# Fifth table moved to on-chip one-hot lookup, with a reordered alpha, M and dense set-up around the lookup rounds

A Trainium2 kernel in raw Bass, reviewed for correctness before it was run.

## The reference

~~~python
import numpy as np
import jax
import jax.numpy as jnp
def _softmax(x, axis=-1):
    return jax.nn.softmax(x, axis=axis)
def _gelu(x):
    return jax.nn.gelu(x, approximate=True)
def _silu(x):
    return jax.nn.silu(x)
def _sigmoid(x):
    return jax.nn.sigmoid(x)
def _layernorm(x, axis=-1, eps=1e-05):
    m = jnp.mean(x, axis=axis, keepdims=True)
    v = jnp.var(x, axis=axis, keepdims=True)
    return (x - m) / jnp.sqrt(v + eps)
def _scatter_add(tgt, idx, src, axis=0):
    return tgt.at[idx].add(src)
def _segment_sum(src, seg, n):
    return jax.ops.segment_sum(src, seg, n)
kernel_name = 'mk_dlrm_tower_d1_rec_r8_1f5de7'
def setup_inputs(seed: int=0):
    np.random.seed(seed)
    _w = jnp.asarray
    def _rec_inputs():
        import jax
        import jax.numpy as jnp
        _tk = jax.random.key(seed)
        dense_ctx = jax.random.normal(jax.random.fold_in(_tk, 190), (2048, 16), jnp.float32)
        ids = jnp.stack([jax.random.randint(jax.random.fold_in(_tk, 200 + f), (2048,), 0, v, jnp.int32) for f, v in enumerate([125000, 1250, 125000, 1000, 12500, 125000, 1000, 1250, 125000, 1000, 12500, 1000, 12500, 1250, 1250, 1250])], axis=1)
        tbl_0 = 0.05 * jax.random.normal(jax.random.fold_in(_tk, 500 + 0), (125000, 16), jnp.float32)
        tbl_1 = 0.05 * jax.random.normal(jax.random.fold_in(_tk, 500 + 1), (1250, 16), jnp.float32)
        tbl_2 = 0.05 * jax.random.normal(jax.random.fold_in(_tk, 500 + 2), (125000, 16), jnp.float32)
        tbl_3 = 0.05 * jax.random.normal(jax.random.fold_in(_tk, 500 + 3), (1000, 16), jnp.float32)
        tbl_4 = 0.05 * jax.random.normal(jax.random.fold_in(_tk, 500 + 4), (12500, 16), jnp.float32)
        tbl_5 = 0.05 * jax.random.normal(jax.random.fold_in(_tk, 500 + 5), (125000, 16), jnp.float32)
        tbl_6 = 0.05 * jax.random.normal(jax.random.fold_in(_tk, 500 + 6), (1000, 16), jnp.float32)
        tbl_7 = 0.05 * jax.random.normal(jax.random.fold_in(_tk, 500 + 7), (1250, 16), jnp.float32)
        tbl_8 = 0.05 * jax.random.normal(jax.random.fold_in(_tk, 500 + 8), (125000, 16), jnp.float32)
        tbl_9 = 0.05 * jax.random.normal(jax.random.fold_in(_tk, 500 + 9), (1000, 16), jnp.float32)
        tbl_10 = 0.05 * jax.random.normal(jax.random.fold_in(_tk, 500 + 10), (12500, 16), jnp.float32)
        tbl_11 = 0.05 * jax.random.normal(jax.random.fold_in(_tk, 500 + 11), (1000, 16), jnp.float32)
        tbl_12 = 0.05 * jax.random.normal(jax.random.fold_in(_tk, 500 + 12), (12500, 16), jnp.float32)
        tbl_13 = 0.05 * jax.random.normal(jax.random.fold_in(_tk, 500 + 13), (1250, 16), jnp.float32)
        tbl_14 = 0.05 * jax.random.normal(jax.random.fold_in(_tk, 500 + 14), (1250, 16), jnp.float32)
        tbl_15 = 0.05 * jax.random.normal(jax.random.fold_in(_tk, 500 + 15), (1250, 16), jnp.float32)
        _rk = jax.random.fold_in(_tk, 7)
        r_x0 = -0.000233584 + 0.999828 * jax.random.normal(jax.random.fold_in(_rk, 101), (2048, 39, 16), jnp.float32)
        W_top1 = 0.0606339 * jax.random.normal(jax.random.fold_in(_tk, 801), (272, 512), jnp.float32)
        W_top2 = 0.0441942 * jax.random.normal(jax.random.fold_in(_tk, 802), (512, 256), jnp.float32)
        W_top3 = 0.0625 * jax.random.normal(jax.random.fold_in(_tk, 803), (256, 1), jnp.float32)
        b_top1 = jnp.zeros((512,), jnp.float32)
        b_top2 = jnp.zeros((256,), jnp.float32)
        return (dense_ctx, ids, tbl_0, tbl_1, tbl_2, tbl_3, tbl_4, tbl_5, tbl_6, tbl_7, tbl_8, tbl_9, tbl_10, tbl_11, tbl_12, tbl_13, tbl_14, tbl_15, r_x0, W_top1, b_top1, W_top2, b_top2, W_top3)
    dense_ctx, ids, tbl_0, tbl_1, tbl_2, tbl_3, tbl_4, tbl_5, tbl_6, tbl_7, tbl_8, tbl_9, tbl_10, tbl_11, tbl_12, tbl_13, tbl_14, tbl_15, r_x0, W_top1, b_top1, W_top2, b_top2, W_top3 = _rec_inputs()
    def _L0_rec_setup():
        import jax, jax.numpy as jnp
        import numpy as np
        B, S, F, D, K = (1024, 16, 39, 16, 16)
        key = jax.random.key(seed)
        k1, k2, k3, k4, k5 = jax.random.split(key, 5)
        xl = jax.random.normal(k1, (B, S, D), dtype=jnp.float32)
        x0 = jax.random.normal(k2, (B, F, D), dtype=jnp.float32)
        w = jnp.broadcast_to(jnp.eye(D, dtype=jnp.float32), (K, D, D)) + 0.02 * jax.random.normal(k3, (K, D, D), dtype=jnp.float32)
        alpha = jnp.ones((S * F, K), dtype=jnp.float32) + 0.02 * jax.random.normal(k4, (S * F, K), dtype=jnp.float32)
        hv = jnp.ones((K, D, 1), dtype=jnp.float32) + 0.02 * jax.random.normal(k5, (K, D, 1), dtype=jnp.float32)
        return {'xl': xl, 'x0': x0, 'w': w, 'alpha': alpha, 'hv': hv}
    _L0_rec_all = _L0_rec_setup()
    _L0_rec_in = {k: v for k, v in _L0_rec_all.items() if k in ('w', 'alpha', 'hv')}
    del _L0_rec_all
    return {'dense_ctx': dense_ctx, 'ids': ids, 'tbl_0': tbl_0, 'tbl_1': tbl_1, 'tbl_2': tbl_2, 'tbl_3': tbl_3, 'tbl_4': tbl_4, 'tbl_5': tbl_5, 'tbl_6': tbl_6, 'tbl_7': tbl_7, 'tbl_8': tbl_8, 'tbl_9': tbl_9, 'tbl_10': tbl_10, 'tbl_11': tbl_11, 'tbl_12': tbl_12, 'tbl_13': tbl_13, 'tbl_14': tbl_14, 'tbl_15': tbl_15, 'r_x0': r_x0, 'W_top1': W_top1, 'b_top1': b_top1, 'W_top2': W_top2, 'b_top2': b_top2, 'W_top3': W_top3, 'L0_rec_w': _L0_rec_in['w'], 'L0_rec_alpha': _L0_rec_in['alpha'], 'L0_rec_hv': _L0_rec_in['hv']}
def reference(dense_ctx, ids, tbl_0, tbl_1, tbl_2, tbl_3, tbl_4, tbl_5, tbl_6, tbl_7, tbl_8, tbl_9, tbl_10, tbl_11, tbl_12, tbl_13, tbl_14, tbl_15, r_x0, W_top1, b_top1, W_top2, b_top2, W_top3, L0_rec_w, L0_rec_alpha, L0_rec_hv):
    import jax
    import jax.numpy as jnp
    def _L0_rec_ref(xl, x0, w, alpha, hv):
        import jax, jax.numpy as jnp
        import numpy as np
        B, S, F, D, K = (1024, 16, 39, 16, 16)
        b, s, d = xl.shape
        f = x0.shape[1]
        A = jnp.repeat(x0, s, axis=1)
        Bm = jnp.repeat(xl, f, axis=2).reshape(b, s * f, d)
        out = jnp.einsum('bnh,bnd,nk,khd,kd->bkh', A, Bm, alpha, w, hv[..., 0])
        return out
    e = jnp.stack([tbl_0[ids[:, 0]], tbl_1[ids[:, 1]], tbl_2[ids[:, 2]], tbl_3[ids[:, 3]], tbl_4[ids[:, 4]], tbl_5[ids[:, 5]], tbl_6[ids[:, 6]], tbl_7[ids[:, 7]], tbl_8[ids[:, 8]], tbl_9[ids[:, 9]], tbl_10[ids[:, 10]], tbl_11[ids[:, 11]], tbl_12[ids[:, 12]], tbl_13[ids[:, 13]], tbl_14[ids[:, 14]], tbl_15[ids[:, 15]]], axis=1)
    z = _L0_rec_ref(e, r_x0, L0_rec_w, L0_rec_alpha, L0_rec_hv)
    z = z.reshape(z.shape[0], -1)
    h = jnp.concatenate([z, dense_ctx], axis=1)
    h = jnp.maximum(h @ W_top1 + b_top1, 0.0)
    h = jnp.maximum(h @ W_top2 + b_top2, 0.0)
    y = h @ W_top3
    return y
_drawn_inputs = setup_inputs
def setup_inputs(seed=0):
    import zlib
    import numpy as np
    out = dict(_drawn_inputs(seed))
    spreads = {'b_top1': (0.0, 0.1), 'b_top2': (0.0, 0.1)}
    factors = {}
    for name, (base, spread) in spreads.items():
        noise = np.random.default_rng([zlib.crc32(name.encode()), seed]).standard_normal(out[name].shape)
        drawn = base * np.exp(spread * noise) if base else spread * noise
        out[name] = jnp.asarray(drawn.astype(out[name].dtype))
    for name, factor in factors.items():
        out[name] = (out[name] * factor).astype(out[name].dtype)
    return out
~~~

## The kernel before

This version passed the check below.

Parts that the change does not touch are left out, as marked.

~~~python
from contextlib import ExitStack
import concourse.bass as bass
import numpy as np
from concourse import mybir
F32 = mybir.dt.float32
F32R = mybir.dt.float32r
F16 = mybir.dt.float16
BF16 = mybir.dt.bfloat16
I32 = mybir.dt.int32
ALU = mybir.AluOpType
ACT = mybir.ActivationFunctionType
P = 128
BATCH = 2048
TABLES = 16
F = 39
FP = 40
D = 16
K = 16
H = 16
EMB = TABLES * D
R = 8
FC = P // R
TB = 256
BT = TB // P
NT = BATCH // TB
HALF = 8
QUADS = 4
STEPS = 10
NPROD = 4
N1, N2 = 512, 256
PRODS = 10
USES = 4
CHUNK_A, CHUNK_B, CHUNK_C = range(3)
CHUNKS = [(CHUNK_C, 2 * FC, F - 2 * FC), (CHUNK_A, 0, FC), (CHUNK_B, FC, FC)]
KINDS = [(zt, CHUNK_C, None) for zt in range(2)]
KINDS += [(zt, chunk, odd) for chunk in (CHUNK_A, CHUNK_B) for zt in range(2) for odd in range(2)]
LAST_OF = [STEPS - 3, STEPS - 1]
MLP_AT = {0: [("L2 1", 2)], 2: [("L3", 2)], 3: [("L1 0", 1)], 4: [("L1 1", 1)], 5: [("L1 2", 1)], 6: [("L1 3", 1)],
          9: [("L2 0", 1)]}
MLP = ["L1 0", "L1 1", "L1 2", "L1 3", "L2 0", "L2 1", "L3"]
MLP_AT_LAST = {0: [("L2 1", 2)], 2: [("L3", 2)], 3: [(what, 1) for what in MLP[:4]], 5: [("L2 0", 1), ("L2 1", 1)],
               7: [("L3", 1)]}
LAG = 2
SMALL = [13, 14, 1, 15]
GATHERED = [i for i in range(TABLES) if i not in SMALL]
GATHERS = [[i for i in GATHERED if i <= 6], [i for i in GATHERED if 6 < i <= 13], [i for i in GATHERED if i > 13]]
ROWS = 125
TABLE_ROWS = [1000 if i in (3, 6, 9, 11) else 1250 for i in range(TABLES)]
CHUNKS_OF = [rows // 2 // ROWS for rows in TABLE_ROWS]
PARTS = 3
HB = BATCH // 2
ROUNDS = [(half, i) for half in range(2) for i in SMALL]
NR = len(ROUNDS)
HOTS_BEFORE = [sum(CHUNKS_OF[i] for _, i in ROUNDS[:r]) for r in range(NR + 1)]
AHEAD = 3
W_ROUND = NR - 4
CUT_ROUND, DENSE_ROUND = W_ROUND - 2, W_ROUND + 1
NIDS = 4
NHOT = 12
IDS_STEP = 5
TABLE_STEP = IDS_STEP + 2 * PARTS - 1
TABLES_STEP = TABLE_STEP + 2 * PARTS - 1
COMBINE_STEP = TABLES_STEP + 3
CUT_STEP = COMBINE_STEP + 4
DENSE_STEP = CUT_STEP + 2 * PARTS - 1 + 2
W1D_STEP = DENSE_STEP + 2 * PARTS - 1
WEIGHTS_STEP = W1D_STEP + 2
N_SMALL_LOADS = 5
N_WEIGHT_LOADS = 16 + 4
DENSE_PARTS = [0, 0, 0, 1, 1, 2]
W_PARTS = [0, 1, 2, 0, 1, 0]
# ... lines 72 to 74 left out
def feature_runs():
    def fits(f, m):
        return 256 * f // F >= m >= 0 and (256 * f + 255) // F < m + R <= EMB
    runs, f = [], 0
    while f < F:
# ... lines 80 to 91 left out
RUNS = feature_runs()
# ... lines 93 to 114 left out
def interaction_tower(nc, dense_ctx, ids, tables, x0, w_top1, b_top1, w_top2, b_top2, w_top3,
                      w, alpha, hv, consts, const_at, out):
    G = FP // 8
    NALPHA = 16 * F
    with ExitStack() as ctx:
        def sb(name, shape, dt=F32):
            return ctx.enter_context(nc.sbuf_tensor(name, shape, dt))
        def bank(name, shape):
            return ctx.enter_context(nc.psum_tensor(name, shape, F32))
        def sem(name):
            return ctx.enter_context(nc.semaphore(name))
# ... lines 126 to 170 left out
        ids_h = sb("ids_h", [P, NT * BT, TABLES], F16)
        small = sb("small", [ROWS, n_chunks, D])
        small_parts = sb("small_parts", [ROWS, n_chunks, PARTS, D], BF16)
        in_half = sb("in_half", [P, 2, NT * BT, TABLES])
        x_in = sb("x_in", [P, 2, BT, F * H])
# ... lines 176 to 178 left out
        prod_c = sb("prod_c", [P, 2, BT, H, P // 2])
        prod_t = sb("prod_t", [P, NPROD, QUADS, TB])
        def words(p, chunk, at, n):
            return prod_ab[:, p, chunk].rearrange("p c h j -> p (c h j)")[:, at:at + n]
        transposed = prod_t[:].rearrange("p b q n -> p (b q n)")
        ids_b = transposed[:, 0:2 * HB].bitcast(F16).rearrange("p (r n) -> p r n", r=NIDS)
        looked_t = transposed[:, 2 * HB:3 * HB].bitcast(BF16).rearrange("p (i n) -> p i n", i=2)
        small_rest = words(0, 0, 0, 2 * n_chunks * D)[0:ROWS].rearrange("p (j c d) -> p j c d", j=2, d=D)
        dense_rest = words(0, 0, 2 * HB, 2 * NT * BT * D).rearrange("p (j c d) -> p j c d", j=2, d=D)
        w1d_rest = words(0, 0, 3 * HB, 2 * D * N1 // P).rearrange("p (j n) -> p j n", j=2)
        n_cut = 2 * G * K * D
        alpha_cut = words(0, 1, 0, n_cut).rearrange("p (i g k d) -> p i g k d", i=2, g=G, k=K)
        w_diag = words(0, 1, n_cut, 2 * P).rearrange("p (z a b) -> p z a b", z=2, a=8)
        picked = words(0, 1, n_cut + 2 * P, 2 * 2 * D * HB // P).rearrange("p (j c i d) -> p j c i d", j=2, i=2, d=D)
        ids_f = words(1, 0, 0, NT * BT * TABLES).rearrange("p (c s) -> p c s", s=TABLES)
        lower_rows = words(1, 0, NT * BT * TABLES, NT * BT * TABLES).rearrange("p (c s) -> p c s", s=TABLES)
        hot = prod_ab[:, 1].rearrange("p i c h j -> p (i c h j)")[:, 0:NHOT * HB // 2].bitcast(BF16).rearrange("p (i n) -> p i n", n=HB)
        w1z = words(1, 1, 2048, 2 * N1).rearrange("p (z n) -> p z n", z=2)
        w2 = words(1, 1, 2048 + 2 * N1, N1 // P * N2).rearrange("p (m n) -> p m n", n=N2)
        z_sb = sb("z_sb", [P, 2, 2, TB])
        z_hi = sb("z_hi", [P, 2, 2, TB], F32R)
        z_lo = sb("z_lo", [P, 2, 2, TB], F32R)
        h1 = sb("h1", [P, N1 // P, TB])
        h1_hi = sb("h1_hi", [P, N1 // P, TB], F32R)
        h1_lo = sb("h1_lo", [P, N1 // P, TB], F32R)
        h2 = sb("h2", [P, N2 // P, TB])
        y = sb("y", [P, NT, TB // QUADS])
        turned = [bank(f"turned{i}", [P, QUADS, TB]) for i in range(2)]
        z_banks = bank("z_banks", [P, 2, 512])
        z_ps = [z_banks[:, i] for i in range(2)]
        shared = [bank(f"shared{i}", [P, 2, TB]) for i in range(2)]
        small_loaded = sem("small_loaded")
        const_loaded = sem("const_loaded")
        dense_loaded = sem("dense_loaded")
        weights_loaded = sem("weights_loaded")
        w1d_loaded = sem("w1d_loaded")
        x_loaded = [sem(f"x_loaded{i}") for i in range(2)]
        gathered = [[sem(f"gathered{i}_{c}") for c in range(3)] for i in range(2)]
        tables_loaded = [sem(f"tables_loaded{i}") for i in range(2)]
        ids_here = sem("ids_here")
        split = sem("split")
        split_act = sem("split_act")
        spread = sem("spread")
        spread_copied = sem("spread_copied")
        hot_ready = sem("hot_ready")
        hot_used = sem("hot_used")
        first_looked = sem("first_looked")
        looked_copied = sem("looked_copied")
        turned_back = sem("turned_back")
        halves_picked = sem("halves_picked")
        looked_ready = sem("looked_ready")
        dense_turned = sem("dense_turned")
        dense_copied = sem("dense_copied")
        h1_kept = sem("h1_kept")
        lo_ready = sem("lo_ready")
        cleared = sem("cleared")
        w3_cleared = sem("w3_cleared")
        setup_pe = sem("setup_pe")
        alpha_summed = sem("alpha_summed")
        alpha_copied = sem("alpha_copied")
        setup_act = sem("setup_act")
        slotted = sem("slotted")
        prod_ready = sem("prod_ready")
        turned_full = sem("turned_full")
        copied = sem("copied")
        z_step = sem("z_step")
        z_drained = sem("z_drained")
        shared_full = sem("shared_full")
        shared_drained = sem("shared_drained")
# ... lines 248 to 253 left out
        def windows(values, m, count, step):
            (pstep, pn), (cstep, cn), _ = values.ap
            return bass.AP(values.tensor, values.offset + m, [[pstep, pn], [cstep, cn], [step, count], [1, R]])
        def at_tile(rows, t):
            if isinstance(t, int):
                return rows[t]
            return rows[bass.ds(t, 1)].squeeze(0)
        def flat(tile):
            return tile[:].rearrange("p a b -> p (a b)")
        def load_tables(queue, j):
            for i in SMALL:
                at = first_chunk[i]
                rows = slice(TABLE_ROWS[i] // 2 * j, TABLE_ROWS[i] // 2 * (j + 1))
                queue.dma_start(small[:, at + j:at + 2 * CHUNKS_OF[i]:2],
                                tables[i][rows].rearrange("(p c) d -> p c d", p=ROWS)).then_inc(tables_loaded[j], 16)
        @block.sync
        def _(sp):
            def load(k, p, again):
                t = 2 * k + p
                if again:
                    sp.wait_ge(prod_ready, PRODS * (t - 1))
                sp.dma_start(x_in[:, p], at_tile(x_rows, t)).then_inc(x_loaded[p], 16)
            sp.dma_start(ids_all[:], ids.rearrange("(c p) s -> p c s", p=P)).then_inc(ids_here, 16)
            sp.dma_start(const[:], consts).then_inc(const_loaded, 16)
            load_tables(sp, 0)
            with nc.allow_non_contiguous_dma(reason="small vectors, one element to a partition"):
                sp.wait_ge(cleared, 2)
                sp.dma_start(alpha_rows[:, 0:NALPHA // P],
# ... lines 282 to 307 left out
        def _(pool):
            pool.wait_ge(ids_here, 16)
            for t in range(NT):
                k, p = divmod(t, 2)
                for chunk in range(3):
                    if k and GATHERS[chunk]:
                        pool.wait_ge(gathered[p][chunk], 16 * len(GATHERS[chunk]) * BT * k)
                    for s in GATHERS[chunk]:
                        for c in range(BT * t, BT * (t + 1)):
# ... lines 317 to 320 left out
        def _(dve):
            done = [0]
            def step(instruction):
                done[0] += 1
                instruction.then_inc(split, 1)
                dve.wait_ge(split, done[0])
            def three_parts(source, rest, part):
                for i in range(PARTS):
                    step(nc.vector.tensor_copy(part(i), source))
# ... lines 330 to 335 left out
            nc.vector.memset(prod_c[:, :, :, :, R * (F - 2 * FC):], 0.0).then_inc(cleared, 1)
            dve.wait_ge(const_loaded, 16)
            step(nc.vector.tensor_copy(ident_h[:], ident))
            dve.wait_ge(ids_here, 16)
            step(nc.vector.tensor_copy(ids_f[:], ids_all[:]))
            bound = half_rows.unsqueeze(1).broadcast_to([P, NT * BT, TABLES])
# ... lines 342 to 345 left out
            def one_hots(r):
                chunks = CHUNKS_OF[ROUNDS[r][1]]
                dve.wait_ge(spread_copied, r + 1)
                for chunk in range(chunks):
                    n = HOTS_BEFORE[r] + chunk
                    if n >= NHOT:
                        dve.wait_ge(hot_used, n - NHOT + 1)
                    nc.vector.tensor_scalar(hot[0:ROWS, n % NHOT], ids_b[0:ROWS, r % NIDS],
                                            row_of[chunks][0:ROWS, chunk:chunk + 1], None,
                                            ALU.is_equal).then_inc(hot_ready, 1)
            def keep_looked(r):
                half, i = ROUNDS[r]
                n = HB // P
                dve.wait_ge(turned_back, r + 1)
                nc.vector.tensor_tensor(
                    picked[:, r % 2], shared[r % 2][:, 0].rearrange("p (c i d) -> p c i d", i=2, d=D),
                    in_half[:, :, n * half:n * (half + 1), i].rearrange("p i c -> p c i").unsqueeze(3).broadcast_to([P, n, 2, D]),
                    ALU.mult).then_inc(halves_picked, 1)
                dve.wait_ge(halves_picked, r + 1)
                nc.vector.tensor_tensor(emb[:, n * half:n * (half + 1), D * i:D * (i + 1)],
                                        picked[:, r % 2, :, 0], picked[:, r % 2, :, 1], ALU.add).then_inc(looked_ready, 1)
            def cut_alpha():
                dve.wait_ge(small_loaded, 16 * N_SMALL_LOADS)
                for z in range(2):
                    step(nc.vector.tensor_tensor(
# ... lines 371 to 377 left out
            def split_dense():
                dve.wait_ge(dense_loaded, 32)
                six = [DENSE_PARTS.index(j) for j in range(PARTS)]
                three_parts(dense_in[:], lambda j: dense_rest[:, j], lambda j: dense_six[:, :, six[j]])
# ... lines 382 to 386 left out
            def split_weights():
                dve.wait_ge(split_act, 3)
                step(nc.vector.tensor_tensor(w1z_lo[:], w1z, w1z_hi[:].bitcast(F32), ALU.subtract))
                step(nc.vector.tensor_tensor(w2_lo[:], w2, w2_hi[:].bitcast(F32), ALU.subtract))
                assert done[0] == WEIGHTS_STEP
            def z_low(k, p):
                t = 2 * k + p
                dve.wait_ge(z_drained, 2 * (t + 1))
                nc.vector.tensor_tensor(z_lo[:, p], z_sb[:, p], z_hi[:, p].bitcast(F32),
                                        ALU.subtract).then_inc(lo_ready, 1)
            def h1_low(t, i):
                dve.wait_ge(shared_drained, USES * t + 1 + i)
                part = slice(2 * i, 2 * i + 2)
                nc.vector.tensor_tensor(h1_lo[:, part], h1[:, part], h1_hi[:, part].bitcast(F32),
                                        ALU.subtract).then_inc(lo_ready, 1)
            def products(k, p, again, last=False):
                t = 2 * k + p
                t_is_first = not again and p == 0
                if again:
                    dve.wait_ge(prod_ready, PRODS * (t - 1))
                embeddings = emb[:, BT * t:BT * (t + 1)] if isinstance(t, int) else emb[:, bass.ds(BT * t, BT)]
                slots_done = 0
                for chunk, feature, count in CHUNKS:
                    if GATHERS[chunk]:
                        dve.wait_ge(gathered[p][chunk], 16 * len(GATHERS[chunk]) * BT * (k + 1))
                    for f, n, m, stride in RUNS:
                        if feature <= f < feature + count:
# ... lines 414 to 416 left out
                            slots_done += 1
                    if chunk == CHUNK_C:
                        dve.wait_ge(x_loaded[p], 16 * (k + 1))
                    dve.wait_ge(slotted, len(RUNS) * t + slots_done)
                    if again:
                        dve.wait_ge(turned_full, STEPS * (t - 2) + {CHUNK_C: 2, CHUNK_A: 6, CHUNK_B: 10}[chunk])
                    for heads in ([slice(0, H)] if chunk == CHUNK_C else [slice(0, HALF), slice(HALF, H)]):
                        for c in range(BT):
                            to = prod_c[:, p, c, heads, 0:R * count] if chunk == CHUNK_C else prod_ab[:, p, chunk, c, heads]
                            rows = x_in[:, p, c].rearrange("p (f h) -> p h f", h=H)[:, heads, feature:feature + count]
                            slots = emb_slot[:, p, c, R * feature:R * (feature + count)]
                            n = heads.stop - heads.start
                            nc.vector.tensor_tensor(
                                to.rearrange("p h (f r) -> p h f r", r=R),
                                rows.unsqueeze(3).broadcast_to([P, n, count, R]),
                                slots.unsqueeze(1).broadcast_to([P, n, R * count]).rearrange("p h (f r) -> p h f r", r=R),
                                ALU.mult).then_inc(prod_ready, 1)
                        if last and chunk == CHUNK_B and heads.start == 0:
                            for i in range(2):
                                h1_low(t - 1, i)
                    if t_is_first and chunk == CHUNK_A:
                        keep_looked(NR - 2)
                        keep_looked(NR - 1)
                        dve.wait_ge(alpha_summed, 2)
                    if chunk == CHUNK_C and again:
                        for i in range(2):
                            h1_low(t - 2, i)
                    if chunk == CHUNK_C and not again and p:
                        split_weights()
                    if chunk == CHUNK_A and (again or p):
                        z_low(k if p else k - 1, 1 - p)
            one_hots(0)
            for j in range(2):
                dve.wait_ge(tables_loaded[j], 16 * len(SMALL))
            for chunks in (slice(0, 2 * CHUNKS_OF[SMALL[0]]), slice(2 * CHUNKS_OF[SMALL[0]], n_chunks)):
                three_parts(small[:, chunks], lambda j: small_rest[:, j, chunks], lambda j: small_parts[:, chunks, j])
            assert done[0] == TABLES_STEP
            step(nc.vector.tensor_scalar(in_half[:, 0], in_half[:, 1], -1.0, 1.0, ALU.mult, ALU.add))
            step(nc.vector.tensor_copy(ident_b[:], ident))
            step(nc.vector.tensor_copy(combine_b[:], const_view("combine")))
            assert done[0] == COMBINE_STEP
            for r in range(1, NR):
                one_hots(r)
                if r >= 2:
                    keep_looked(r - 2)
                if r == CUT_ROUND:
                    cut_alpha()
                if r == DENSE_ROUND:
                    split_dense()
            dve.wait_ge(looked_ready, len(SMALL))
            products(0, 0, False)
            dve.wait_ge(hot_used, HOTS_BEFORE[-1])
            dve.wait_ge(looked_ready, NR)
            products(0, 1, False)
            with dve.Fori(1, NT // 2 - 1) as k:
                products(k, 0, True)
                products(k, 1, True)
# ... lines 474 to 476 left out
            for zt in range(2):
                dve.wait_ge(z_drained, 2 * t + zt + 1)
                nc.vector.tensor_tensor(z_lo[:, p, zt], z_sb[:, p, zt], z_hi[:, p, zt].bitcast(F32),
                                        ALU.subtract).then_inc(lo_ready, 1)
            for i in range(2):
                dve.wait_ge(shared_full, USES * t + 1 + i)
                m = 2 * i + 1
                for to in (h1, h1_hi):
                    nc.vector.tensor_scalar(to[:, m], turned[i][:, 2], b1[:, m:m + 1], 0.0, ALU.add, ALU.max).then_inc(h1_kept, 1)
                dve.wait_ge(h1_kept, 2 * (i + 1))
                h1_low(t, i)
            dve.wait_ge(shared_full, USES * t + 3)
            nc.vector.tensor_scalar(h2[:, 1], shared[1][:, 0], b2[:, 1:2], 0.0, ALU.add, ALU.max).then_inc(h1_kept, 1)
        @block.scalar
        def _(act):
            act.wait_ge(cleared, 1)
            nc.scalar.activation(w3[:], m_c[:, 0:N2 // P], ACT.Copy).then_inc(w3_cleared, 1)
            load_tables(act, 1)
            def copy_spread(r):
                act.wait_ge(spread, r + 1)
                if r >= NIDS:
                    act.wait_ge(hot_ready, HOTS_BEFORE[r - NIDS + 1])
                nc.scalar.activation(ids_b[:, r % NIDS], flat(turned[r % 2]), ACT.Copy).then_inc(spread_copied, 1)
            def copy_looked(r):
                if r >= 2:
                    act.wait_ge(turned_back, r - 1)
                n = 2 * PARTS * D
                for part in range(2):
                    if part == 0:
                        act.wait_ge(first_looked, r + 1)
                    else:
                        act.wait_ge(hot_used, HOTS_BEFORE[r + 1])
                    nc.scalar.activation(looked_t[0:n, r % 2, 512 * part:512 * (part + 1)], z_ps[part][0:n], ACT.Copy).then_inc(
                        looked_copied, 1)
            def w_hv():
                act.wait_ge(setup_pe, 1)
                act.wait_ge(small_loaded, 16 * N_SMALL_LOADS)
                for z in range(2):
                    nc.scalar.activation(whv_diag[:, z], flat(turned[0])[:, 512 * z + 384:512 * z + 512], ACT.Copy,
                                         scale=hv_col[:, z:z + 1]).then_inc(setup_act, 1)
            def copy_alpha():
                act.wait_ge(alpha_summed, 2)
                for z in range(2):
                    nc.scalar.activation(alpha_slot[:, z], flat(turned[0])[:, 512 * z:512 * z + FP * R], ACT.Copy).then_inc(alpha_copied, 1)
            def copy_m():
                act.wait_ge(setup_pe, 2)
                act.wait_ge(cleared, 3)
                m_view = [turned[1][:, i] for i in range(3)]
                for odd in range(2):
                    cols = slice(K * odd, K * (odd + 1))
                    for chunk in (CHUNK_A, CHUNK_B):
                        nc.scalar.activation(
                            m_ab[:, chunk, odd::2, cols],
                            m_view[chunk].rearrange("p (k h) -> p h k", h=H)[:, odd::2, :], ACT.Copy).then_inc(setup_act, 1)
                    rows = slice(64 * odd, 64 * (odd + 1))
                    nc.scalar.activation(
                        m_c[rows, :, cols],
                        m_view[CHUNK_C].rearrange("p (k h) -> p h k", h=H)[rows, odd::2, :], ACT.Copy).then_inc(setup_act, 1)
            def split_high():
                act.wait_ge(weights_loaded, 16 * N_WEIGHT_LOADS)
                nc.scalar.activation(w1z_hi[:], w1z, ACT.Copy).then_inc(split_act, 1)
                nc.scalar.activation(w2_hi[:], w2, ACT.Copy).then_inc(split_act, 1)
                act.wait_ge(w3_cleared, 1)
                nc.scalar.activation(w3[:, :, 0], w3_in[:], ACT.Copy).then_inc(split_act, 1)
            for r in range(AHEAD):
                copy_spread(r)
            for r in range(NR):
                if r + AHEAD < NR:
                    copy_spread(r + AHEAD)
                if r == W_ROUND:
                    w_hv()
                if r == NR - 1:
                    copy_alpha()
                copy_looked(r)
                if r == W_ROUND:
                    split_high()
            copy_m()
            for i in range(2):
                act.wait_ge(dense_turned, i + 1)
                nc.scalar.activation(dense_t[:].rearrange("p t n -> p (t n)")[:, 4 * TB * i:4 * TB * (i + 1)],
                                     z_ps[i][0:len(DENSE_PARTS) * D].bitcast(BF16), ACT.Copy).then_inc(dense_copied, 1)
            def copy_products(t, p, s, again):
                n = STEPS * t + s
                act.wait_ge(turned_full, n + 1)
                if again or s >= NPROD:
                    act.wait_ge(z_step, n - NPROD + 1)
                nc.scalar.activation(prod_t[:, (STEPS * p + s) % NPROD], turned[s % 2][:], ACT.Copy).then_inc(copied, 1)
            def drain_z(t, p, zt):
                act.wait_ge(z_step, STEPS * t + LAST_OF[zt] + 1)
                nc.scalar.activation(z_sb[:, p, zt], z_ps[zt][:, 0:TB], ACT.Copy)
                nc.scalar.activation(z_hi[:, p, zt], z_ps[zt][:, 0:TB], ACT.Copy).then_inc(z_drained, 1)
            def mlp_drain(what, t):
                use = USES * t
                if what in ("L1 1", "L1 3"):
                    m = int(what[3]) - 1
                    source = shared[m // 2]
                    act.wait_ge(shared_full, use + m // 2 + 1)
                    for i in range(2):
                        for to in (h1, h1_hi):
                            last = nc.scalar.activation(to[:, m + i], source[:, i], ACT.Relu, bias=b1[:, m + i:m + i + 1])
                    last.then_inc(shared_drained, 1)
                elif what == "L2 1":
                    act.wait_ge(shared_full, use + 3)
                    for i in range(2):
                        last = nc.scalar.activation(h2[:, i], shared[0][:, i], ACT.Relu, bias=b2[:, i:i + 1])
                    last.then_inc(shared_drained, 1)
                elif what == "L3":
                    act.wait_ge(shared_full, use + 4)
                    to = y[:, t] if isinstance(t, int) else y[:, bass.ds(t, 1)].squeeze(1)
                    nc.scalar.activation(to, shared[1][:, 0, 0:TB // QUADS], ACT.Copy).then_inc(shared_drained, 1)
            def tile(k, p, earlier, mlp_at=MLP_AT):
                t = 2 * k + p
# ... lines 589 to 605 left out
            for i in range(2):
                act.wait_ge(shared_full, USES * t + 1 + i)
                for to in (h1, h1_hi):
                    last = nc.scalar.activation(to[:, 2 * i], turned[i][:, 0], ACT.Relu, bias=b1[:, 2 * i:2 * i + 1])
                last.then_inc(shared_drained, 1)
            act.wait_ge(shared_full, USES * t + 3)
            nc.scalar.activation(h2[:, 0], shared[0][:, 0], ACT.Relu, bias=b2[:, 0:1]).then_inc(shared_drained, 1)
            mlp_drain("L3", t)
            act.wait_ge(shared_drained, USES * NT)
            act.dma_start(out_rows, y[0:P:P // QUADS]).then_inc(y_stored, 16)
            act.wait_ge(y_stored, 16)
        @block.tensor
        def _(pe):
            mm = nc.tensor.matmul
            def spread_ids(r):
                half, i = ROUNDS[r]
                if r >= 2:
                    pe.wait_ge(spread_copied, r - 1)
                for c in range(HB // P):
                    last = mm(flat(turned[r % 2])[:, P * c:P * (c + 1)],
# ... lines 626 to 628 left out
            def look_up(r, part):
                i = ROUNDS[r][1]
                if r:
                    pe.wait_ge(looked_copied, 2 * (r - 1) + part + 1)
                for chunk in range(CHUNKS_OF[i]):
                    n = HOTS_BEFORE[r] + chunk
# ... lines 635 to 637 left out
                    last = mm(z_ps[part][0:2 * PARTS * D, :],
                              small_parts[:, at:at + 2].rearrange("p i j d -> p (i j d)"),
                              hot[0:ROWS, n % NHOT, 512 * part:512 * (part + 1)],
                              start=chunk == 0, stop=chunk == CHUNKS_OF[i] - 1)
                    if part == 1:
                        last.then_inc(hot_used, 1)
                if part == 0:
                    last.then_inc(first_looked, 1)
            def turn_back(r):
                pe.wait_ge(looked_copied, 2 * (r + 1))
                if r == 0:
                    pe.wait_ge(split, COMBINE_STEP)
                if r >= 2:
                    pe.wait_ge(looked_ready, r - 1)
                for c in range(HB // P):
                    last = mm(shared[r % 2][:, 0, 2 * D * c:2 * D * (c + 1)],
                              looked_t[0:2 * PARTS * D, r % 2, P * c:P * (c + 1)],
                              combine_b[0:2 * PARTS * D], start=True, stop=True)
                last.then_inc(turned_back, 1)
            def turn_w():
                pe.wait_ge(split, CUT_STEP - 2)
                pe.wait_ge(spread_copied, NR)
                for z in range(2):
                    last = nc.tensor.transpose(flat(turned[0])[:, 512 * z + 384:512 * z + 512],
                                               w_diag[:, z].rearrange("p a b -> p (a b)"), ident)
                last.then_inc(setup_pe, 1)
            def sum_alpha(z, groups):
                pe.wait_ge(setup_act, 2)
                pe.wait_ge(split, CUT_STEP)
                for g in groups:
                    for side in range(2):
                        last = mm(flat(turned[0])[:, 512 * z + 8 * R * g:512 * z + 8 * R * (g + 1)],
                                  alpha_cut[:, side, g, 8 * z:8 * (z + 1)].rearrange("p k d -> p (k d)"),
                                  slot[:, g, side], start=side == 0, stop=side == 1)
                if groups[-1] == G - 1:
                    last.then_inc(alpha_summed, 1)
            def make_m():
                pe.wait_ge(alpha_copied, 2)
                for z in range(2):
                    for chunk in (CHUNK_A, CHUNK_B):
                        mm(turned[1][:, chunk, P * z:P * (z + 1)], alpha_slot[:, z, P * chunk:P * (chunk + 1)], whv_diag[:, z],
                           start=True, stop=True)
                    for odd in range(2):
                        last = mm(turned[1][64 * odd:64 * (odd + 1), CHUNK_C, P * z:P * (z + 1)],
                                  alpha_slot[:, z, 2 * P:2 * P + 64], whv_diag[:, z], start=True, stop=True,
                                  tile_position=(0, 64 * odd))
                last.then_inc(setup_pe, 1)
            def turn_dense():
                pe.wait_ge(split, DENSE_STEP)
                pe.wait_ge(looked_copied, 2 * NR)
                for i in range(2):
                    for c in range(NT * BT // 2):
                        last = nc.tensor.transpose(z_ps[i][0:len(DENSE_PARTS) * D].bitcast(BF16)[:, P * c:P * (c + 1)],
                                                   dense_six[:, NT * BT // 2 * i + c].rearrange("p j d -> p (j d)"), ident_b[:])
                    last.then_inc(dense_turned, 1)
            def turn(k, p, s, first):
                t = 2 * k + p
                n = STEPS * t + s
                zt, chunk, odd = KINDS[s]
                if s % 2 == 0:
                    pe.wait_ge(prod_ready, PRODS * t + BT * (s // 2 + 1))
                if not first or s >= 2:
                    pe.wait_ge(copied, n - 1)
                for q in range(QUADS):
                    h = HALF * zt + 2 * q
                    for c in range(BT):
                        if chunk == CHUNK_C:
                            slots = prod_c[:, p, c, h:h + 2].rearrange("p h j -> p (h j)")
                        else:
                            slots = prod_ab[:, p, chunk, c, h + odd]
                        last = nc.tensor.transpose(turned[s % 2][:, q, P * c:P * (c + 1)], slots, ident)
                last.then_inc(turned_full, 1)
            def contract(k, p, s, first):
                t = 2 * k + p
                n = STEPS * t + s
                zt, chunk, odd = KINDS[s]
                pe.wait_ge(copied, n + 1)
                if s < 2 and not first:
# ... lines 716 to 723 left out
            def mlp(what, t, p):
# ... lines 725 to 727 left out
                if layer == "L1":
                    if m == 0 and isinstance(t, int) and t == 0:
                        pe.wait_ge(split, WEIGHTS_STEP)
                        pe.wait_ge(w1d_loaded, 16 * len(W_PARTS))
                        pe.wait_ge(looked_ready, NR)
                    if m == 0:
                        pe.wait_ge(lo_ready, 3 * t + 1)
# ... lines 735 to 796 left out
            def tile(k, p, earlier, following, mlp_at=MLP_AT):
                t = 2 * k + p
                nk, np_ = (k, 1) if p == 0 else (k + 1, 0)
                for s in range(STEPS):
                    if s + 2 < STEPS:
                        turn(k, p, s + 2, not earlier)
                    elif following:
                        turn(nk, np_, s + 2 - STEPS, False)
                    contract(k, p, s, not earlier)
# ... lines 806 to 812 left out
            for r in range(NR):
                if r + AHEAD < NR:
                    spread_ids(r + AHEAD)
                if r == W_ROUND:
                    turn_w()
                if r == 1:
                    pe.wait_ge(split, TABLES_STEP)
                look_up(r, 0)
                if r:
                    turn_back(r - 1)
                if r > W_ROUND and r < NR - 1:
                    sum_alpha(r - W_ROUND - 1, range(0, 3))
                elif r == NR - 1:
                    make_m()
                look_up(r, 1)
                if r > W_ROUND and r < NR - 1:
                    sum_alpha(r - W_ROUND - 1, range(3, G))
            turn_dense()
            turn_back(NR - 1)
            turn(0, 0, 0, True)
            pe.wait_ge(setup_act, 8)
            turn(0, 0, 1, True)
            pe.wait_ge(dense_copied, 2)
            tile(0, 0, 0, True)
            tile(0, 1, 1, True)
            with pe.Fori(1, NT // 2 - 1) as k:
                tile(k, 0, 2, True)
                tile(k, 1, 2, True)
            tile(NT // 2 - 1, 0, 2, True)
            tile(NT // 2 - 1, 1, 2, False, MLP_AT_LAST)
            last_mlp()
_INS = ["dense_ctx", "ids"] + [f"tbl_{i}" for i in range(TABLES)] + [
    "r_x0", "W_top1", "b_top1", "W_top2", "b_top2", "W_top3", "L0_rec_w", "L0_rec_alpha", "L0_rec_hv"]
def kernel(**inputs):
# ... lines 847 to 852 left out
    for name in _INS:
        a = _np.ascontiguousarray(inputs[name])
        arrays[f"in_{name}"] = a
        args[name] = nc.dram_tensor(f"in_{name}", a.shape, _mybir.dt.from_np(a.dtype), kind="ExternalInput").ap()
# ... lines 857 to 863 left out
    consts = nc.dram_tensor("in_consts", arrays["in_consts"].shape, _mybir.dt.float32, kind="ExternalInput").ap()
    out = nc.dram_tensor("out_y", (BATCH, 1), _mybir.dt.float32, kind="ExternalOutput").ap()
# ... lines 866 to 871 left out
~~~

## The change

Table 9 joins the tables that are looked up by one-hot matmuls, so the gather queue has one table less per tile and the lookup runs ten rounds. The first table gets its own load semaphore, so it can be split before the rest arrive. The alpha sums are formed in slot-major order with 64-column matmuls and then transposed. The copies of M and the dense transposes move into the last lookup rounds, using `turned[0]` and `turned[1]`, so less set-up remains before the first tile.

~~~diff
--- before.py
+++ after.py
@@ -40,9 +40,9 @@
 MLP = ["L1 0", "L1 1", "L1 2", "L1 3", "L2 0", "L2 1", "L3"]
 MLP_AT_LAST = {0: [("L2 1", 2)], 2: [("L3", 2)], 3: [(what, 1) for what in MLP[:4]], 5: [("L2 0", 1), ("L2 1", 1)],
                7: [("L3", 1)]}
 LAG = 2
-SMALL = [13, 14, 1, 15]
+SMALL = [13, 14, 9, 1, 15]
 GATHERED = [i for i in range(TABLES) if i not in SMALL]
 GATHERS = [[i for i in GATHERED if i <= 6], [i for i in GATHERED if 6 < i <= 13], [i for i in GATHERED if i > 13]]
 ROWS = 125
 TABLE_ROWS = [1000 if i in (3, 6, 9, 11) else 1250 for i in range(TABLES)]
@@ -53,9 +53,9 @@
 NR = len(ROUNDS)
 HOTS_BEFORE = [sum(CHUNKS_OF[i] for _, i in ROUNDS[:r]) for r in range(NR + 1)]
 AHEAD = 3
 W_ROUND = NR - 4
-CUT_ROUND, DENSE_ROUND = W_ROUND - 2, W_ROUND + 1
+CUT_ROUND, DENSE_ROUND = W_ROUND - 2, W_ROUND
 NIDS = 4
 NHOT = 12
 IDS_STEP = 5
 TABLE_STEP = IDS_STEP + 2 * PARTS - 1
@@ -189,8 +189,9 @@
         n_cut = 2 * G * K * D
         alpha_cut = words(0, 1, 0, n_cut).rearrange("p (i g k d) -> p i g k d", i=2, g=G, k=K)
         w_diag = words(0, 1, n_cut, 2 * P).rearrange("p (z a b) -> p z a b", z=2, a=8)
         picked = words(0, 1, n_cut + 2 * P, 2 * 2 * D * HB // P).rearrange("p (j c i d) -> p j c i d", j=2, i=2, d=D)
+        alpha_by_slot = words(0, 1, n_cut + 2 * P + 4 * D * HB // P, 3 * 2 * P).rearrange("p (q n) -> p q n", q=3)
         ids_f = words(1, 0, 0, NT * BT * TABLES).rearrange("p (c s) -> p c s", s=TABLES)
         lower_rows = words(1, 0, NT * BT * TABLES, NT * BT * TABLES).rearrange("p (c s) -> p c s", s=TABLES)
         hot = prod_ab[:, 1].rearrange("p i c h j -> p (i c h j)")[:, 0:NHOT * HB // 2].bitcast(BF16).rearrange("p (i n) -> p i n", n=HB)
         w1z = words(1, 1, 2048, 2 * N1).rearrange("p (z n) -> p z n", z=2)
@@ -213,8 +214,9 @@
         weights_loaded = sem("weights_loaded")
         w1d_loaded = sem("w1d_loaded")
         x_loaded = [sem(f"x_loaded{i}") for i in range(2)]
         gathered = [[sem(f"gathered{i}_{c}") for c in range(3)] for i in range(2)]
+        table_loaded = [sem(f"table_loaded{i}") for i in range(2)]
         tables_loaded = [sem(f"tables_loaded{i}") for i in range(2)]
         ids_here = sem("ids_here")
         split = sem("split")
         split_act = sem("split_act")
@@ -234,8 +236,9 @@
         cleared = sem("cleared")
         w3_cleared = sem("w3_cleared")
         setup_pe = sem("setup_pe")
         alpha_summed = sem("alpha_summed")
+        alpha_turned = sem("alpha_turned")
         alpha_copied = sem("alpha_copied")
         setup_act = sem("setup_act")
         slotted = sem("slotted")
         prod_ready = sem("prod_ready")
@@ -264,9 +267,10 @@
             for i in SMALL:
                 at = first_chunk[i]
                 rows = slice(TABLE_ROWS[i] // 2 * j, TABLE_ROWS[i] // 2 * (j + 1))
                 queue.dma_start(small[:, at + j:at + 2 * CHUNKS_OF[i]:2],
-                                tables[i][rows].rearrange("(p c) d -> p c d", p=ROWS)).then_inc(tables_loaded[j], 16)
+                                tables[i][rows].rearrange("(p c) d -> p c d", p=ROWS)).then_inc(
+                                    (tables_loaded if i != SMALL[0] else table_loaded)[j], 16)
         @block.sync
         def _(sp):
             def load(k, p, again):
                 t = 2 * k + p
@@ -436,21 +440,24 @@
                                 h1_low(t - 1, i)
                     if t_is_first and chunk == CHUNK_A:
                         keep_looked(NR - 2)
                         keep_looked(NR - 1)
-                        dve.wait_ge(alpha_summed, 2)
+                        dve.wait_ge(alpha_turned, 1)
                     if chunk == CHUNK_C and again:
                         for i in range(2):
                             h1_low(t - 2, i)
                     if chunk == CHUNK_C and not again and p:
                         split_weights()
                     if chunk == CHUNK_A and (again or p):
                         z_low(k if p else k - 1, 1 - p)
+            def split_tables(tables, loaded):
+                for j in range(2):
+                    dve.wait_ge(loaded[j], 16 * len(tables))
+                chunks = slice(first_chunk[tables[0]], first_chunk[tables[-1]] + 2 * CHUNKS_OF[tables[-1]])
+                three_parts(small[:, chunks], lambda j: small_rest[:, j, chunks], lambda j: small_parts[:, chunks, j])
+            split_tables(SMALL[:1], table_loaded)
             one_hots(0)
-            for j in range(2):
-                dve.wait_ge(tables_loaded[j], 16 * len(SMALL))
-            for chunks in (slice(0, 2 * CHUNKS_OF[SMALL[0]]), slice(2 * CHUNKS_OF[SMALL[0]], n_chunks)):
-                three_parts(small[:, chunks], lambda j: small_rest[:, j, chunks], lambda j: small_parts[:, chunks, j])
+            split_tables(SMALL[1:], tables_loaded)
             assert done[0] == TABLES_STEP
             step(nc.vector.tensor_scalar(in_half[:, 0], in_half[:, 1], -1.0, 1.0, ALU.mult, ALU.add))
             step(nc.vector.tensor_copy(ident_b[:], ident))
             step(nc.vector.tensor_copy(combine_b[:], const_view("combine")))
@@ -496,33 +503,42 @@
                 act.wait_ge(spread, r + 1)
                 if r >= NIDS:
                     act.wait_ge(hot_ready, HOTS_BEFORE[r - NIDS + 1])
                 nc.scalar.activation(ids_b[:, r % NIDS], flat(turned[r % 2]), ACT.Copy).then_inc(spread_copied, 1)
-            def copy_looked(r):
+            def copy_looked(r, part):
+                n = 2 * PARTS * D
+                if part == 0:
+                    act.wait_ge(first_looked, r + 1)
+                else:
+                    act.wait_ge(hot_used, HOTS_BEFORE[r + 1])
                 if r >= 2:
                     act.wait_ge(turned_back, r - 1)
-                n = 2 * PARTS * D
-                for part in range(2):
-                    if part == 0:
-                        act.wait_ge(first_looked, r + 1)
-                    else:
-                        act.wait_ge(hot_used, HOTS_BEFORE[r + 1])
-                    nc.scalar.activation(looked_t[0:n, r % 2, 512 * part:512 * (part + 1)], z_ps[part][0:n], ACT.Copy).then_inc(
-                        looked_copied, 1)
+                nc.scalar.activation(looked_t[0:n, r % 2, 512 * part:512 * (part + 1)], z_ps[part][0:n], ACT.Copy).then_inc(
+                    looked_copied, 1)
             def w_hv():
                 act.wait_ge(setup_pe, 1)
                 act.wait_ge(small_loaded, 16 * N_SMALL_LOADS)
                 for z in range(2):
                     nc.scalar.activation(whv_diag[:, z], flat(turned[0])[:, 512 * z + 384:512 * z + 512], ACT.Copy,
                                          scale=hv_col[:, z:z + 1]).then_inc(setup_act, 1)
+            def copy_alpha_sums():
+                act.wait_ge(alpha_summed, 1)
+                nc.scalar.activation(alpha_by_slot[:, 0:2], turned[0][:, 0:2], ACT.Copy).then_inc(alpha_copied, 1)
+                nc.scalar.activation(alpha_by_slot[0:64, 2], turned[0][0:64, 2], ACT.Copy).then_inc(alpha_copied, 1)
             def copy_alpha():
-                act.wait_ge(alpha_summed, 2)
+                act.wait_ge(alpha_turned, 1)
                 for z in range(2):
                     nc.scalar.activation(alpha_slot[:, z], flat(turned[0])[:, 512 * z:512 * z + FP * R], ACT.Copy).then_inc(alpha_copied, 1)
+            def copy_dense():
+                for i in range(2):
+                    act.wait_ge(dense_turned, i + 1)
+                    nc.scalar.activation(dense_t[:].rearrange("p t n -> p (t n)")[:, 4 * TB * i:4 * TB * (i + 1)],
+                                         flat(turned[1])[0:len(DENSE_PARTS) * D, 512 * i:512 * (i + 1)].bitcast(BF16),
+                                         ACT.Copy).then_inc(dense_copied, 1)
             def copy_m():
                 act.wait_ge(setup_pe, 2)
                 act.wait_ge(cleared, 3)
-                m_view = [turned[1][:, i] for i in range(3)]
+                m_view = [turned[0][:, i] for i in range(3)]
                 for odd in range(2):
                     cols = slice(K * odd, K * (odd + 1))
                     for chunk in (CHUNK_A, CHUNK_B):
                         nc.scalar.activation(
@@ -544,18 +560,20 @@
                 if r + AHEAD < NR:
                     copy_spread(r + AHEAD)
                 if r == W_ROUND:
                     w_hv()
-                if r == NR - 1:
+                copy_looked(r, 0)
+                if r == W_ROUND + 1:
+                    copy_alpha_sums()
+                elif r == W_ROUND + 2:
                     copy_alpha()
-                copy_looked(r)
+                elif r == NR - 1:
+                    copy_m()
+                copy_looked(r, 1)
                 if r == W_ROUND:
                     split_high()
-            copy_m()
-            for i in range(2):
-                act.wait_ge(dense_turned, i + 1)
-                nc.scalar.activation(dense_t[:].rearrange("p t n -> p (t n)")[:, 4 * TB * i:4 * TB * (i + 1)],
-                                     z_ps[i][0:len(DENSE_PARTS) * D].bitcast(BF16), ACT.Copy).then_inc(dense_copied, 1)
+                elif r == W_ROUND + 2:
+                    copy_dense()
             def copy_products(t, p, s, again):
                 n = STEPS * t + s
                 act.wait_ge(turned_full, n + 1)
                 if again or s >= NPROD:
@@ -660,35 +678,43 @@
                 for z in range(2):
                     last = nc.tensor.transpose(flat(turned[0])[:, 512 * z + 384:512 * z + 512],
                                                w_diag[:, z].rearrange("p a b -> p (a b)"), ident)
                 last.then_inc(setup_pe, 1)
-            def sum_alpha(z, groups):
+            def sum_alpha():
                 pe.wait_ge(setup_act, 2)
                 pe.wait_ge(split, CUT_STEP)
-                for g in groups:
+                for q in range(3):
                     for side in range(2):
-                        last = mm(flat(turned[0])[:, 512 * z + 8 * R * g:512 * z + 8 * R * (g + 1)],
-                                  alpha_cut[:, side, g, 8 * z:8 * (z + 1)].rearrange("p k d -> p (k d)"),
-                                  slot[:, g, side], start=side == 0, stop=side == 1)
-                if groups[-1] == G - 1:
-                    last.then_inc(alpha_summed, 1)
-            def make_m():
+                        for g in range(2 * q, min(G, 2 * q + 2)):
+                            last = mm(turned[0][64 * (g % 2):64 * (g % 2) + 64, q], slot[:, g, side],
+                                      alpha_cut[:, side, g].rearrange("p k d -> p (k d)"),
+                                      start=side == 0, stop=side == 1, tile_position=(0, 64 * (g % 2)))
+                last.then_inc(alpha_summed, 1)
+            def turn_alpha():
                 pe.wait_ge(alpha_copied, 2)
                 for z in range(2):
+                    for q in range(3):
+                        n = P if q < 2 else 64
+                        last = nc.tensor.transpose(flat(turned[0])[:, 512 * z + P * q:512 * z + P * q + n],
+                                                   alpha_by_slot[0:n, q, P * z:P * (z + 1)], ident[0:n, 0:n])
+                last.then_inc(alpha_turned, 1)
+            def make_m():
+                pe.wait_ge(alpha_copied, 4)
+                for z in range(2):
                     for chunk in (CHUNK_A, CHUNK_B):
-                        mm(turned[1][:, chunk, P * z:P * (z + 1)], alpha_slot[:, z, P * chunk:P * (chunk + 1)], whv_diag[:, z],
+                        mm(turned[0][:, chunk, P * z:P * (z + 1)], alpha_slot[:, z, P * chunk:P * (chunk + 1)], whv_diag[:, z],
                            start=True, stop=True)
                     for odd in range(2):
-                        last = mm(turned[1][64 * odd:64 * (odd + 1), CHUNK_C, P * z:P * (z + 1)],
+                        last = mm(turned[0][64 * odd:64 * (odd + 1), CHUNK_C, P * z:P * (z + 1)],
                                   alpha_slot[:, z, 2 * P:2 * P + 64], whv_diag[:, z], start=True, stop=True,
                                   tile_position=(0, 64 * odd))
                 last.then_inc(setup_pe, 1)
             def turn_dense():
                 pe.wait_ge(split, DENSE_STEP)
-                pe.wait_ge(looked_copied, 2 * NR)
+                pe.wait_ge(spread_copied, NR)
                 for i in range(2):
                     for c in range(NT * BT // 2):
-                        last = nc.tensor.transpose(z_ps[i][0:len(DENSE_PARTS) * D].bitcast(BF16)[:, P * c:P * (c + 1)],
+                        last = nc.tensor.transpose(flat(turned[1])[0:len(DENSE_PARTS) * D, 512 * i:512 * (i + 1)].bitcast(BF16)[:, P * c:P * (c + 1)],
                                                    dense_six[:, NT * BT // 2 * i + c].rearrange("p j d -> p (j d)"), ident_b[:])
                     last.then_inc(dense_turned, 1)
             def turn(k, p, s, first):
                 t = 2 * k + p
@@ -819,21 +845,23 @@
                     pe.wait_ge(split, TABLES_STEP)
                 look_up(r, 0)
                 if r:
                     turn_back(r - 1)
-                if r > W_ROUND and r < NR - 1:
-                    sum_alpha(r - W_ROUND - 1, range(0, 3))
+                if r == W_ROUND + 1:
+                    sum_alpha()
+                elif r == W_ROUND + 2:
+                    turn_alpha()
                 elif r == NR - 1:
                     make_m()
                 look_up(r, 1)
-                if r > W_ROUND and r < NR - 1:
-                    sum_alpha(r - W_ROUND - 1, range(3, G))
-            turn_dense()
+                if r == W_ROUND + 2:
+                    turn_dense()
             turn_back(NR - 1)
+            pe.wait_ge(setup_act, 8)
             turn(0, 0, 0, True)
-            pe.wait_ge(setup_act, 8)
+            pe.wait_ge(dense_copied, 2)
             turn(0, 0, 1, True)
-            pe.wait_ge(dense_copied, 2)
+            pe.wait_ge(looked_copied, 2 * NR)
             tile(0, 0, 0, True)
             tile(0, 1, 1, True)
             with pe.Fori(1, NT // 2 - 1) as k:
                 tile(k, 0, 2, True)
~~~

## The check

The check is the build for the chip, then a run in the instruction-level simulator with its race detector on. The run must end, and the outputs must be finite and agree with the reference within bounds. The ways it can end:

A. it passes
B. a data race: two accesses to the same memory (SBUF, PSUM or DRAM) that nothing orders, a PSUM bank conflict among them
C. a semaphore race: a wait that different increments can meet, or an increment or clear that is not ordered with a wait and can change what the wait sees
D. deadlock or hang: instructions wait on each other for ever, whether the build finds the cycle, the simulator stops, or the run times out
E. NaN or inf turns up in an output or on the way
F. wrong values: finite, but they differ from the reference by more than the check allows
G. a read of memory that was never written or still holds another tile's data, or an access out of bounds
H. the build refuses the kernel: no space, an operand or instruction that the hardware rules do not allow, or a check of the builder such as low-precision accumulation
I. the chip stops the program with an error

## The review, before the run

**Sizes.** `NR` is 10, `W_ROUND` 6, `CUT_ROUND` 4 and `DENSE_ROUND` 6. `HOTS_BEFORE` is [0,5,10,14,19,24,29,34,38,43,48]. `one_hots` and `look_up` both index by the global `n % NHOT`, so mixing 4 and 5 chunks is consistent.

**Overlays.**
- With 48 chunks (if `n_chunks` sums `SMALL`), `small_rest` takes words 0..1536, below `dense_rest` at 2048.
- In `words(0, 1)`, `alpha_cut` ends at 2560, `w_diag` at 2816 and `picked` at 3328. `alpha_by_slot` fills 3328..4096, exactly the 4096 words available.
- Chunk B of the first tile overwrites all of this after `dve.wait_ge(alpha_turned, 1)`. That follows `turn_alpha`, which follows `sum_alpha` and `turn_w` in PE order, and it follows the ACT write through `alpha_copied`.

**Table loads.** `table_loaded[j]` reaches 16 and `tables_loaded[j]` reaches 64, which match `16 * len(tables)` for one and four tables. The split still takes five steps per call, so `TABLES_STEP` holds. Table 9 loads 500 rows as 125 by 4, into slots `at + j` with step 2.

**`turned[0]`, in order.**
- The spread ids are gone at `pe.wait_ge(spread_copied, NR)` in `turn_w`.
- `sum_alpha` overwrites the `w_diag` transposes only after `setup_act` 2.
- `turn_alpha` waits for `alpha_copied` 2, and `make_m` waits for 4; ACT adds two and two.
- `turn(0, 0, 0)` waits for `setup_act` 8, which is 2 + 6.

**`turned[1]`.** The last spread is round 9. `turn_dense` waits for `spread_copied` 10, and `turn(0, 0, 1)` waits for `dense_copied` 2. Dense halves 0 and 1 lie in different banks, so ACT may read one while PE fills the other.

**Accumulation.** In `sum_alpha`, q=0 and q=1 share a bank. Within one q, groups g and g+1 are open together, but on partitions 0–63 and 64–127. The Trainium skill's PSUM page says a starting matmul clears bits per bank and per written quadrant, so neither clears the other. The q=1 start clears q=0's bits only after q=0 is finished, and the data stays.

**Layout.** Sums land at row `64*(g%2)+slot`, block `g//2`. The transpose puts them at column `512z + 64g + slot`, as before. Rows 64–127 of block 2 are neither written nor read, because n=64 there and the identity is cut to match. `copy_alpha` reads 320 columns, and 128+128+64 are written.

**Deadlock, late rounds.**
- Round 6: `turn_w` needs `copy_spread(9)`, which needs `hot_ready` 29. DVE reaches that at r=5 with `hot_used` at most 17, from round 3.
- Round 7: `sum_alpha` needs `w_hv` and the cut at DVE r=4. ACT takes `copy_looked(7, 0)` first, which needs `first_looked` 8 and `turned_back` 6.
- Round 8: `turn_alpha` needs ACT's round 7 sums. `look_up(8, 1)` needs `looked_copied` 16. `turn_dense` needs DVE r=6. `copy_dense` comes after `copy_looked(8, 1)`.
- Round 9: `make_m` needs `copy_alpha` from round 8, and `turn_back(8)` needs `looked_copied` 18. After the loop, `turn_back(9)` needs `looked_ready` 8, which DVE gives at r=9.

No cycle appears.

**First tile.** `looked_ready` 5 covers rounds 0–4, hence all five tables of half 0. Chunk C needs tables 13–15, all small. `GATHERS[1]` loses table 9 and its waits scale with `len`. `hot` is overwritten by the second tile only after `hot_used` 48.

**`looked_t` and z banks.** Both parts of `copy_looked` wait for `turned_back` r-1. `contract` starts after `looked_copied` 20.

**Numerics.** The summands are the same with the operands exchanged. The extra transpose moves fp32 unchanged.

**Least trust.** `small` and `small_parts` grow by 1280 bytes per partition. The limit is roughly 208 KiB, and several allocations are out of sight. `row_of[4]` and `first_chunk` are also out of sight, though both are used generically. Next comes the interleaved column-tiled accumulation.

Chances: A 76%, B 5%, C 2%, D 4%, E 1%, F 4%, G 2%, H 5%, I 1%.

Forecast: A

## The result

The version passed the check.

## Why

The version passed the build, the simulator run with the race detector, and the comparison. The reasons below are read from the code.

**`turned[0]`.** This PSUM tensor carries five set-up things in turn before the products, and each hand-over has a wait.
- The last spread ids are gone before `turn_w`, by `pe.wait_ge(spread_copied, NR)`.
- `sum_alpha` overwrites the first block of the transposed weights after `pe.wait_ge(setup_act, 2)`.
- `turn_alpha` overwrites the sums after `pe.wait_ge(alpha_copied, 2)`, and `make_m` overwrites the transposes after `pe.wait_ge(alpha_copied, 4)`. `copy_alpha_sums` and `copy_alpha` add two each.
- The first product transposes come after `pe.wait_ge(setup_act, 8)`: two from `w_hv` and six from `copy_m`.

The last wait moved in front of `turn(0, 0, 0, True)`, since M moved from `turned[1]` to `turned[0]`. In its old place an indirect order would remain: `turn_back(NR - 1)` just before waits for `looked_copied` 20, which ACT raises in `copy_looked(9, 1)`, after `copy_m` in its program order. That variant was not run.

**`turned[1]`.** The dense transposes start after `spread_copied` reaches 10 and are drained before `turn(0, 0, 1, True)` by `pe.wait_ge(dense_copied, 2)`. Each half is 512 fp32 columns, one bank. ACT can read the first while PE fills the second.

**Semaphore counts.** `alpha_summed` is now raised once. Both of its old waits were changed: ACT waits for 1, and DVE waits for `alpha_turned`. The old `dve.wait_ge(alpha_summed, 2)` would never have been met (not run). The table loads split into 16 on `table_loaded[j]` and 64 on `tables_loaded[j]`, matching `16 * len(tables)`. The gather counts on both sides use `len(GATHERS[chunk])`.

**Engine order.** Copies now stand between the two halves of `copy_looked`, so a cycle was the main danger.
- In round 7 ACT takes `copy_looked(r, 0)` first and then waits for the sums. PE issues these after `look_up(r, 0)`.
- In round 8 `turn_alpha` needs only ACT's copies from round 7. In round 9 `make_m` needs `copy_alpha` from round 8.
- `copy_dense` follows `copy_looked(r, 1)` of round 8, as `turn_dense` follows `look_up(r, 1)`.
- `turn_dense` needs the DVE's dense split, which the DVE issues at r=6. Its last one-hot there waits for `hot_used` 22, which round 4 gives.

**The alpha sums.** Two groups are open at once in one bank, but on partitions 0–63 and 64–127. The Trainium skill's PSUM page says that a starting matmul clears the written-bits of the bank only in the quadrants it writes. Sharing a quadrant could have lost the first group's partial sum (not run). The third block has only 64 valid rows. `n = P if q < 2 else 64` keeps the transpose from reading the rest.

**Scratch memory.** `alpha_by_slot` fills words 3328 to 4096 of a region of 4096, right after `picked`. Chunk B of the first tile overwrites it after `alpha_turned`. `keep_looked(NR - 1)` just above also waits for `turned_back` 10, which PE raises after `turn_alpha`.

**What remains open.** The allocation lines, `first_chunk`, `row_of` and parts of the waits in `look_up` are left out. That they fit is known from the pass alone. No run shows which of these waits are strictly needed, nor whether the change saves time.

## On a chip

No chip run is shown. The open place is the interleaved alpha accumulation: the Trainium skill's PSUM page reports the per-quadrant clearing as measured on trn2, which supports it, but this kernel's own tile positions were not run there. Error on the chip and speed rest on nothing shown.

## The review in hindsight

The forecast was right. The deciding step was the ordered walk through `turned[0]`, with counts at each hand-over: "`turn_alpha` waits for `alpha_copied` 2, and `make_m` waits for 4; ACT adds two and two", ending in "`setup_act` 8, which is 2 + 6". With the round-by-round check of rounds 6 to 9, it closed two likely faults, a PSUM overwrite and a cycle between PE and ACT.

The accumulation was also settled by the right rule, quadrants rather than banks.

The place given the least trust, SBUF space, could not be settled from the printed lines. The review worked out the growth of 1280 bytes per partition and left a small chance for a refusal. That was a fair use of what was printed.

One point could have been stronger. For the reuse of `alpha_by_slot` it relied on `alpha_turned` alone. `keep_looked(NR - 1)`, one line earlier, already waits for a PE increment issued after `turn_alpha`.

## What to carry to other kernels

When a set-up stage moves to another PSUM buffer, list that buffer's tenants in order and find the wait at each hand-over, including the first use by the main loop. When a semaphore gets fewer increments, look up every wait on it, because one old threshold above the new total is enough to hang the kernel. Before accepting two accumulation groups open in one bank that both begin with `start=True`, check that they lie in different 32-partition quadrants. When work is put between the halves of a pipelined copy, walk both engines' programs round by round.
